# GpSimd stream: how the residual tile x1 is saved into x1b at the start of each tile's second half

A Trainium2 kernel in raw Bass, reviewed for correctness before it was run.

## The reference

~~~python
import numpy as np
import jax
import jax.numpy as jnp
def _softmax(x, axis=-1):
    return jax.nn.softmax(x, axis=axis)
def _gelu(x):
    return jax.nn.gelu(x, approximate=True)
def _silu(x):
    return jax.nn.silu(x)
def _sigmoid(x):
    return jax.nn.sigmoid(x)
def _layernorm(x, axis=-1, eps=1e-05):
    m = jnp.mean(x, axis=axis, keepdims=True)
    v = jnp.var(x, axis=axis, keepdims=True)
    return (x - m) / jnp.sqrt(v + eps)
def _scatter_add(tgt, idx, src, axis=0):
    return tgt.at[idx].add(src)
def _segment_sum(src, seg, n):
    return jax.ops.segment_sum(src, seg, n)
kernel_name = 'mk_sandwich_d1_jaxref_r4_c14b80'
def setup_inputs(seed: int=0):
    np.random.seed(seed)
    _w = jnp.asarray
    def _L0_attn_setup():
        import jax, jax.numpy as jnp
        import numpy as np
        D_MODEL = 256
        N_HEADS = 16
        HEAD_DIM = D_MODEL // N_HEADS
        MAX_LEN = 512
        BATCH = 2
        SEQ = 512
        key = jax.random.key(seed)
        ks = jax.random.split(key, 10)
        s = 1.0 / np.sqrt(D_MODEL)
        inp = {'x': jax.random.normal(ks[0], (BATCH, SEQ, D_MODEL), dtype=jnp.float32), 'Wq': jax.random.uniform(ks[1], (D_MODEL, D_MODEL), jnp.float32, -s, s), 'bq': jax.random.uniform(ks[2], (D_MODEL,), jnp.float32, -s, s), 'Wk': jax.random.uniform(ks[3], (D_MODEL, D_MODEL), jnp.float32, -s, s), 'bk': jax.random.uniform(ks[4], (D_MODEL,), jnp.float32, -s, s), 'Wv': jax.random.uniform(ks[5], (D_MODEL, D_MODEL), jnp.float32, -s, s), 'bv': jax.random.uniform(ks[6], (D_MODEL,), jnp.float32, -s, s), 'Wo': jax.random.uniform(ks[7], (D_MODEL, D_MODEL), jnp.float32, -s, s), 'bo': jax.random.uniform(ks[8], (D_MODEL,), jnp.float32, -s, s), 'rel_emb': jax.random.normal(ks[9], (MAX_LEN * 2 - 1, HEAD_DIM), dtype=jnp.float32)}
        return inp
    _L0_attn_in = _L0_attn_setup()
    def _L0_ffn_setup():
        import jax, jax.numpy as jnp
        import numpy as np
        B, S, D = (8, 1024, 256)
        E, R, K = (6, 16, 2)
        key = jax.random.key(seed)
        ks = jax.random.split(key, 9)
        sc = 0.02
        return {'x': jax.random.normal(ks[0], (B, S, D), jnp.float32), 'base_W': jax.random.normal(ks[1], (D, D), jnp.float32) * sc, 'base_b': jax.random.normal(ks[2], (D,), jnp.float32) * sc, 'shared_A': jax.random.normal(ks[3], (R, D), jnp.float32) * sc, 'shared_B': jax.random.normal(ks[4], (D, R), jnp.float32) * sc, 'routed_A': jax.random.normal(ks[5], (E, R, D), jnp.float32) * sc, 'routed_B': jax.random.normal(ks[6], (E, D, R), jnp.float32) * sc, 'router_W': jax.random.normal(ks[7], (E, D), jnp.float32) * sc, 'router_b': jax.random.normal(ks[8], (E,), jnp.float32) * sc}
    _L0_ffn_in = _L0_ffn_setup()
    _d = {'L0_attn_x': _L0_attn_in['x'], 'L0_attn_Wq': _L0_attn_in['Wq'], 'L0_attn_bq': _L0_attn_in['bq'], 'L0_attn_Wk': _L0_attn_in['Wk'], 'L0_attn_bk': _L0_attn_in['bk'], 'L0_attn_Wv': _L0_attn_in['Wv'], 'L0_attn_bv': _L0_attn_in['bv'], 'L0_attn_Wo': _L0_attn_in['Wo'], 'L0_attn_bo': _L0_attn_in['bo'], 'L0_attn_rel_emb': _L0_attn_in['rel_emb'], 'L0_ffn_base_W': _L0_ffn_in['base_W'], 'L0_ffn_base_b': _L0_ffn_in['base_b'], 'L0_ffn_shared_A': _L0_ffn_in['shared_A'], 'L0_ffn_shared_B': _L0_ffn_in['shared_B'], 'L0_ffn_routed_A': _L0_ffn_in['routed_A'], 'L0_ffn_routed_B': _L0_ffn_in['routed_B'], 'L0_ffn_router_W': _L0_ffn_in['router_W'], 'L0_ffn_router_b': _L0_ffn_in['router_b']}
    _x0 = _d['L0_attn_x']
    _d['L0_attn_x'] = jax.random.normal(jax.random.fold_in(jax.random.key(seed), 1), (16, 1024, 256), dtype=_x0.dtype)
    del _x0
    return _d
def reference(L0_attn_x, L0_attn_Wq, L0_attn_bq, L0_attn_Wk, L0_attn_bk, L0_attn_Wv, L0_attn_bv, L0_attn_Wo, L0_attn_bo, L0_attn_rel_emb, L0_ffn_base_W, L0_ffn_base_b, L0_ffn_shared_A, L0_ffn_shared_B, L0_ffn_routed_A, L0_ffn_routed_B, L0_ffn_router_W, L0_ffn_router_b):
    def _L0_attn_ref(x, Wq, bq, Wk, bk, Wv, bv, Wo, bo, rel_emb):
        import jax, jax.numpy as jnp
        import numpy as np
        D_MODEL = 256
        N_HEADS = 16
        HEAD_DIM = D_MODEL // N_HEADS
        MAX_LEN = 512
        BATCH = 2
        SEQ = 512
        B, L, _ = x.shape
        def lin(x, W, b):
            return jnp.einsum('bld,ed->ble', x, W) + b
        def split_heads(t):
            return t.reshape(B, L, N_HEADS, HEAD_DIM).transpose(0, 2, 1, 3)
        q = split_heads(lin(x, Wq, bq))
        k = split_heads(lin(x, Wk, bk))
        v = split_heads(lin(x, Wv, bv))
        r = jnp.arange(L)
        idx = r[None, :] - r[:, None] + (MAX_LEN - 1)
        rel = rel_emb[idx]
        qk = jnp.einsum('bhld,bhrd->bhlr', q, k) / np.sqrt(HEAD_DIM)
        qk = qk + jnp.einsum('bhld,lrd->bhlr', q, rel)
        att = jax.nn.softmax(qk, axis=-1)
        out = jnp.einsum('bhlr,bhrd->bhld', att, v)
        out = out.transpose(0, 2, 1, 3).reshape(B, L, D_MODEL)
        return lin(out, Wo, bo)
    def _L0_ffn_ref(x, base_W, base_b, shared_A, shared_B, routed_A, routed_B, router_W, router_b):
        import jax, jax.numpy as jnp
        import numpy as np
        B, S, D = (8, 1024, 256)
        E, R, K = (6, 16, 2)
        base_out = jax.lax.stop_gradient(jnp.einsum('bsi,oi->bso', x, base_W) + base_b)
        shared_out = jnp.einsum('bsr,or->bso', jnp.einsum('bsi,ri->bsr', x, shared_A), shared_B)
        logits = jnp.einsum('bsi,ei->bse', x, router_W) + router_b
        gate = jax.nn.softmax(logits, axis=-1)
        topk_w, topk_i = jax.lax.top_k(gate, K)
        sparse_w = jnp.sum(jax.nn.one_hot(topk_i, E, dtype=gate.dtype) * topk_w[..., None], axis=-2)
        sparse_w = sparse_w / (jnp.sum(sparse_w, axis=-1, keepdims=True) + 1e-06)
        h = jnp.einsum('bsi,eri->bser', x, routed_A)
        routed_outs = jnp.einsum('bser,eor->bseo', h, routed_B)
        routed_out = jnp.einsum('bseo,bse->bso', routed_outs, sparse_w)
        return base_out + shared_out + routed_out
    x = L0_attn_x
    x = x + _layernorm(_L0_attn_ref(_layernorm(x, axis=-1), L0_attn_Wq, L0_attn_bq, L0_attn_Wk, L0_attn_bk, L0_attn_Wv, L0_attn_bv, L0_attn_Wo, L0_attn_bo, L0_attn_rel_emb), axis=-1)
    x = x + _layernorm(_L0_ffn_ref(_layernorm(x, axis=-1), L0_ffn_base_W, L0_ffn_base_b, L0_ffn_shared_A, L0_ffn_shared_B, L0_ffn_routed_A, L0_ffn_routed_B, L0_ffn_router_W, L0_ffn_router_b), axis=-1)
    return x
_drawn_inputs = setup_inputs
def setup_inputs(seed=0):
    import zlib
    import numpy as np
    out = dict(_drawn_inputs(seed))
    spreads = {}
    factors = {}
    for name, (base, spread) in spreads.items():
        noise = np.random.default_rng([zlib.crc32(name.encode()), seed]).standard_normal(out[name].shape)
        drawn = base * np.exp(spread * noise) if base else spread * noise
        out[name] = jnp.asarray(drawn.astype(out[name].dtype))
    for name, factor in factors.items():
        out[name] = (out[name] * factor).astype(out[name].dtype)
    return out
~~~

## The kernel before

This version passed the check below.

Parts that the change does not touch are left out, as marked.

~~~python
from contextlib import ExitStack
import numpy as np
import concourse.bass as bass
from concourse import mybir
B, L, D = 16, 1024, 256
H, HD = 16, 16
MAX_LEN = 512
NREL = 2 * MAX_LEN - 1
E, R = 6, 16
P = 128
NT = B * L // P
TPB = L // P
JC = L // P
NJP = JC // 2
IW = 32
NI = P // IW
NG = NJP * NI
ROWS = 96
SPLIT = (0, 0, 1)
SPLIT_ST = (0, 1, 0)
TWC = 3 * P
NU = 2 * L
NA = R + E * R
NH = NA + E
EPS = 1e-5
NBUF = 3
def buffer(t, g):
    return (t * NG + g) % NBUF
def sandwich_kernel(nc, x, wqT, bq, wkT, bk, wvT, bv, woT, bo, relT, baseT, base_b,
                    shAT, shBT, roAT, roBT, rtT, rtb, out):
    f32, f16 = mybir.dt.float32, mybir.dt.float16
    ALU = mybir.AluOpType
    ACT = mybir.ActivationFunctionType
    AX = mybir.AxisListType
    qk_s = nc.dram_tensor("qk_s", (2, 2, B + 1, D, L), f16, kind="Internal").ap()
    v_s = nc.dram_tensor("v_s", ((B + 1) * TPB, P, H * 32), f32, kind="Internal").ap()
    t_s = nc.dram_tensor("t_s", (2, HD, NU + 1), f16, kind="Internal").ap()
    tw_s = nc.dram_tensor("tw_s", (ROWS, NU), f16, kind="Internal").ap()
    ctx = ExitStack()
    with ctx:
        def sb(name, shape, dt=f32):
            return ctx.enter_context(nc.sbuf_tensor(name, shape, dt))
        def sem(name):
            return ctx.enter_context(nc.semaphore(name))
# ... lines 45 to 108 left out
        yn = sb("yn", [P, D])
        x1 = sb("x1", [P, D])
        x1b = sb("x1b", [P, D])
        xn1 = sb("xn1", [P, D])
        x1T = sb("x1T", [P, 2, P])
# ... lines 114 to 149 left out
        sc = ctx.enter_context(nc.psum_tensor("sc", [P, 6, 512], f32))
        pw = ctx.enter_context(nc.psum_tensor("pw", [P, 512], f32))
        pm = ctx.enter_context(nc.psum_tensor("pm", [P, 512], f32))
# ... lines 153 to 230 left out
        N_CONST = 20 * 16
# ... lines 232 to 273 left out
            sp.wait_ge(s_tst, 32)
            for s in range(2):
                for k, part in enumerate(SPLIT_ST):
                    r = (3 * s + k) * HD
                    sp.dma_start(tw_s[r:r + HD, :], t_s[part, :, 1 - s:1 - s + NU]).then_inc(s_tws, 16)
            sp.wait_ge(s_tws, 6 * 16)
            def load_window(it, jp):
                u = (TPB - 1) * P - it * P + 2 * P * jp
                sp.dma_start(tw[:, jp, :], tw_s[:, bass.ds(u, TWC)] if not isinstance(u, int)
                             else tw_s[:, u:u + TWC]).then_inc(s_tw[jp], 16)
            def load_raw(b, it):
                for s in range(2):
                    for k, part in enumerate(SPLIT):
                        r = (3 * s + k) * HD
                        src = qk_s[part, 0, b].rearrange("(h d) t -> d h t", d=HD)
                        sp.dma_start(raw[r:r + HD, :, :], src[:, :, it * P:it * P + P] if isinstance(it, int)
                                     else src[:, :, bass.ds(it * P, P)]).then_inc(s_raw, 16)
            def load_keys(b, jp):
                for s in range(2):
                    for k, part in enumerate(SPLIT_ST):
                        r = (3 * s + k) * HD
                        src = qk_s[part, 1, b].rearrange("(h s d) t -> s d h t", s=2, d=HD)
                        j = 2 * P * jp
                        sp.dma_start(ks[r:r + HD, :, j:j + 2 * P], src[s, :, :, j:j + 2 * P])\
                          .then_inc(s_ks[jp], 16)
            def load_values(b, jp):
                n = b * TPB + 2 * jp
                src = v_s[n:n + 2] if isinstance(n, int) else v_s[bass.ds(n, 2)]
                sp.dma_start(vs[:, 2 * jp:2 * jp + 2, :, :].rearrange("p c h d -> p c (h d)"),
                             src.rearrange("c p f -> p c f")).then_inc(s_vs[jp], 16)
            def after(sem, value):
                sp.wait_ge(sem, value)
                sp.sem_inc(s_step, 1)
            def tile(b, it, att, proj, a, bb, new=False, last=False, end=False, wrap=False, first=False):
                t = b * TPB + it
                n = t + TPB
                if att:
                    if not first:
                        after(s_scores, t * NG)
                        load_window(it, NJP - 1)
                        if new:
                            after(s_qkst, n * 64)
                            load_keys(b, NJP - 1)
                    after(s_mask, t * NI + NI)
                    if last:
                        load_raw(b + 1, 0)
                    else:
                        load_raw(b, it + 1)
                if a:
                    after(s_x1, t - 1)
                    row = (t - 1) * P
                    sp.dma_start(xr[:, :], x[row:row + P, :] if isinstance(row, int)
                                 else x[bass.ds(row, P), :]).then_inc(s_xr, 16)
                if new:
                    after(s_pv, t * NJP)
                    after(s_vst, n * 16)
                    load_values(b, NJP - 1)
                if att and not end:
                    nit = 0 if last else it + 1
                    after(s_scores, t * NG + NI)
                    load_window(nit, 0)
                    if last:
                        load_keys(b + 1, 0)
                if proj:
                    after(s_xn, n + 2)
                    row = it * P if wrap else (n + 2) * P
                    sp.dma_start(xin[:, :], x[row:row + P, :] if isinstance(row, int)
                                 else x[bass.ds(row, P), :]).then_inc(s_x, 16)
                if last and not end:
                    after(s_pv, t * NJP + 1)
                    load_values(b + 1, 0)
                if att and not end:
                    after(s_scores, t * NG + 2 * NI)
                    load_window(nit, 1)
                    if last:
                        load_keys(b + 1, 1)
                if proj:
                    after(s_qks, n + 1)
                    for part, src in ((0, qkh), (1, qkl)):
                        for sel in range(2):
                            dst = qk_s[part, sel, b + 1].rearrange("(c p) t -> p c t", p=P)
                            sp.dma_start(dst[:, :, it * P:it * P + P] if isinstance(it, int)
                                         else dst[:, :, bass.ds(it * P, P)],
                                         src[:, 2 * sel:2 * sel + 2, :]).then_inc(s_qkst, 16)
                if last and not end:
                    after(s_pv, t * NJP + 2)
                    load_values(b + 1, 1)
                if att and not end:
                    after(s_scores, t * NG + 3 * NI)
                    load_window(nit, 2)
                    if last:
                        load_keys(b + 1, 2)
                if proj:
                    after(s_v, n + 1)
                    dst = v_s[n] if isinstance(n, int) else v_s[bass.ds(n, 1)].rearrange("a p f -> (a p) f")
                    sp.dma_start(dst, vpad[:, :, :].rearrange("p h d -> p (h d)")).then_inc(s_vst, 16)
                if last and not end:
                    after(s_pv, t * NJP + 3)
                    load_values(b + 1, 2)
                if bb:
                    after(s_res, t - 1)
                    row = (t - 2) * P
                    sp.dma_start(out[row:row + P, :] if isinstance(row, int)
                                 else out[bass.ds(row, P), :], res[:, :]).then_inc(s_out, 16)
            tile(-1, 0, False, True, False, False)
            with sp.Fori(1, TPB) as it:
                tile(-1, it, False, True, False, False)
            for jp in range(NJP):
                load_window(0, jp)
            sp.wait_ge(s_qkst, TPB * 64)
            load_raw(0, 0)
            load_keys(0, 0)
            sp.wait_ge(s_vst, TPB * 16)
            load_values(0, 0)
            for jp in range(1, NJP):
                load_keys(0, jp)
                load_values(0, jp)
            tile(0, 0, True, True, False, False, first=True)
            tile(0, 1, True, True, True, False)
            with sp.Fori(2, TPB - 1) as it:
                tile(0, it, True, True, True, True)
            tile(0, TPB - 1, True, True, True, True, last=True)
            def batch(b, wrap=False, turn=False, end=False):
                tile(b, 0, True, True, True, True, new=True, wrap=wrap)
                with sp.Fori(1, TPB - 1 - turn) as it:
                    tile(b, it, True, True, True, True, wrap=wrap)
                if turn:
                    tile(b, TPB - 2, True, True, True, True, wrap=True)
                tile(b, TPB - 1, True, True, True, True, last=True, end=end, wrap=wrap or turn)
            with sp.Fori(1, B - 2) as b:
                batch(b)
            batch(B - 2, turn=True)
            batch(B - 1, wrap=True, end=True)
            tile(B, 0, False, False, True, True)
            tile(B, 1, False, False, False, True)
            sp.wait_ge(s_out, NT * 16 + 16)
            sp.wait_ge(s_x, (NT + TPB + 1) * 16)
            sp.wait_ge(s_qkst, (NT + TPB) * 64)
            sp.wait_ge(s_vst, (NT + TPB) * 16)
        @block.gpsimd
        def _(pool):
            g = nc.gpsimd
            g.memset(ident[:, :], 1.0)
            g.memset(ident16[:, :], 1.0)
            g.memset(ones16[:, :], 1.0)
            g.memset(mask_h[:, :, :], 1.0)
            g.memset(mask_q[:, :, :], 1.0)
            g.memset(mask_r[:, :, :], 1.0)
            g.memset(tri[:, :, :], 1.0)
            g.memset(mhalf[:, :], -0.5)
            g.memset(eps[:, :], EPS)
            g.memset(one[:, :], 1.0)
            g.memset(vpad[:, :, :], 1.0)
            g.memset(nmm[:, :, :], 0.0)
            pool.drain()
            def keep(v, op, base, pattern, mult):
                g.affine_select(out=v, in_=v, compare_op=op, fill=0.0, base=base, pattern=pattern,
                                channel_multiplier=mult)
            keep(ident[:, :], ALU.is_equal, 0, [[-1, P]], 1)
            keep(ident16[:, :], ALU.is_equal, 0, [[-1, H]], 1)
            keep(ones16[:, :], ALU.is_ge, H - 1, [[0, P]], -1)
            keep(mask_h[:, :, :], ALU.is_equal, 0, [[-1, H], [0, IW]], 1)
            half = ROWS // 2
            q4 = mask_q[:, :, :].rearrange("p (h s) i -> p h s i", s=2)
            r4 = mask_r[:, :, :].rearrange("p h (i s) -> p h i s", s=2)
            keep(q4[:, :, 0, :], ALU.is_ge, half - 1, [[0, H // 2], [0, IW]], -1)
            keep(q4[:, :, 1, :], ALU.is_ge, -half, [[0, H // 2], [0, IW]], 1)
            keep(r4[:, :, :, 0], ALU.is_ge, half - 1, [[0, H], [0, IW // 2]], -1)
            keep(r4[:, :, :, 1], ALU.is_ge, -half, [[0, H], [0, IW // 2]], 1)
            keep(tri[:, :, :], ALU.is_gt, 0, [[1, E], [-1, E]], 0)
            pool.drain().then_inc(s_cpool, 1)
            def mask(i):
                src = raw[:, :, i * IW:(i + 1) * IW]
                g.tensor_tensor(qm[:, i, :, :], src, mask_q[:, :, :], ALU.mult)
                g.tensor_tensor(rm[:, i, :, :, :].rearrange("p i h s -> p h i s"),
                                src.rearrange("p h (i s) -> p h i s", s=2),
                                mask_r[:, :, :].rearrange("p h (i s) -> p h i s", s=2),
                                ALU.mult).then_inc(s_mask, 1)
            def rstd(dst, mv, ve):
                g.tensor_tensor(ve[:, :], mv[:, 1:2], eps[:, :], ALU.add)
                pool.drain()
                return g.tensor_tensor(dst[:, :], ve[:, :], mhalf[:, :], ALU.pow)
            def split(two, whole, inc):
                g.tensor_tensor(two[0], whole, ones_like(whole), ALU.mult)
                pool.drain()
                g.tensor_tensor(two[1], whole, two[0], ALU.subtract).then_inc(inc, 1)
            def ones_like(x):
                return one[0:x.shape[0], :].to_broadcast(tuple(x.shape))
            def flat(x):
                return x.rearrange("p c i -> p (c i)")
            def tile(t, n, att, proj, a, b, ph=None):
                if att:
                    if isinstance(t, int) and t == 0:
                        pool.wait_ge(s_raw, 96)
                        for i in range(NI - 1):
                            mask(i)
                    pool.wait_ge(s_scores, t * NG)
                    mask(NI - 1)
                if b:
                    pool.wait_ge(s_x1T, t - 1)
                    pool.drain()
                    g.tensor_copy(x1b[:, :], x1[:, :])
                if proj:
                    pool.wait_ge(s_mv0, n + 2)
                    rstd(rs0, mv0, ve0).then_inc(s_rs0, 1)
                if a:
                    pool.wait_ge(s_wst, t)
                    pool.wait_ge(s_part, t * NJP)
                    g.tensor_tensor(wp[:, :, :, :].rearrange("p j h d -> p (j h) d"),
                                    parts[:, :, :, :].rearrange("p j h d -> p (j h) d"),
                                    wst[:, :, :].rearrange("p j (h a) -> p (j h) a", a=1)
                                    .to_broadcast((P, NJP * H, 17)), ALU.mult).then_inc(s_wp, 1)
                    pool.drain()
                    wf = wp[:, :, :, :].rearrange("p j h d -> p (j h d)")
                    o2 = osum2[:, :, :, :].rearrange("p j h d -> p (j h d)")
                    n2 = 2 * H * 17
                    g.tensor_tensor(o2, wf[:, 0:n2], wf[:, n2:2 * n2], ALU.add)
                    pool.drain()
                    g.tensor_tensor(osum[:, :, :].rearrange("p h d -> p (h d)"), o2[:, 0:n2 // 2],
                                    o2[:, n2 // 2:n2], ALU.add).then_inc(s_osum, 1)
                if proj:
                    pool.wait_ge(s_qkf, n + 1)
                    g.tensor_tensor(qkb[:, :, :], qkf[:, :, :],
                                    b_qk[:, :].rearrange("p (e a) -> p e a", a=1).to_broadcast((P, 4, P)), ALU.add)
                    pool.drain()
                    pool.wait_ge(s_qkst, n * 64)
                    split([flat(qkh[:, :, :]), flat(qkl[:, :, :])], flat(qkb[:, :, :]), s_qks)
                if proj:
                    pool.wait_ge(s_vst, n * 16)
                    pool.wait_ge(s_vf, n + 1)
                    g.tensor_tensor(vpad[:, :, 0:HD], vf[:, :].rearrange("p (h d) -> p h d", d=HD),
                                    b_v[:, :].rearrange("p (h d) -> p h d", d=HD), ALU.add).then_inc(s_v, 1)
                if a:
                    pool.wait_ge(s_y0, t)
                    g.tensor_tensor(y[:, :], y0[:, :], b_o[:, :], ALU.add).then_inc(s_y, 1)
                if b:
                    pool.wait_ge(s_y20, t - 1)
                    g.tensor_tensor(y2[:, :], y20[:, :], b_base[:, :], ALU.add).then_inc(s_y2, 1)
                if a:
                    pool.wait_ge(s_mv1, t)
                    rstd(rs1, mv1, ve1).then_inc(s_rs1, 1)
                if b:
                    pool.wait_ge(s_mv3, t - 1)
                    rstd(rs3, mv3, ve3).then_inc(s_rs3, 1)
                if a:
                    pool.wait_ge(s_xr, t * 16)
                    pool.wait_ge(s_yn, t)
                    g.tensor_tensor(x1[:, :], yn[:, :], xr[:, :], ALU.add).then_inc(s_x1, 1)
                if att:
                    pool.wait_ge(s_raw, t * 96 + 192)
                    pool.wait_ge(s_scores, t * NG + NG - NI + 1)
                    mask(0)
                if a:
                    pool.wait_ge(s_mv2, t)
                    rstd(rs2, mv2, ve2).then_inc(s_rs2, 1)
                if att:
                    for i in range(1, NI - 1):
                        pool.wait_ge(s_scores, t * NG + NG - NI + i + 1)
                        mask(i)
                if b:
                    pool.wait_ge(s_y2n, t - 1)
                    pool.wait_ge(s_out, (t - 1) * 16)
                    g.tensor_tensor(res[:, :], y2n[:, :], x1b[:, :], ALU.add).then_inc(s_res, 1)
            pool.wait_ge(s_mv0, 1)
            rstd(rs0, mv0, ve0).then_inc(s_rs0, 1)
            passes(pool, tile)
        @block.tensor
        def _(pe):
            mm = nc.tensor.matmul
            pe.wait_ge(s_const, N_CONST)
            pe.wait_ge(s_cpool, 1)
            pe.wait_ge(s_cdve, 1)
            def scores(g, c, buf):
                jp, i = divmod(g, NI)
                bank = sc[:, 2 * buf + c, :]
                out3 = bank.rearrange("p (h i) -> p h i", i=IW)
                j = (2 * jp + c) * P
                for h in range(H // 2):
                    last = mm(bank[:, 2 * h * IW:(2 * h + 2) * IW], ks[:, h, j:j + P],
                              qm[:, i, 2 * h:2 * h + 2, :].rearrange("p h i -> p (h i)"),
                              start=(h == 0), stop=False, skip_group_check=True)
                for k in range(IW // 2):
                    u = P - 1 - (i * IW + 2 * k) + c * P
                    last = mm(out3[:, :, 2 * k:2 * k + 2], tw[:, jp, u:u + P], rm[:, i, k, :, :],
                              start=False, stop=False, skip_group_check=True)
                return last
            def transpose_max(g_count):
                pe.wait_ge(s_rmax, g_count)
                nc.tensor.transpose(p_max, r2[:, :], ident[:, :]).then_inc(s_maxT, 1)
            def shift(buf, g_count):
                pe.wait_ge(s_nm, g_count)
                for c in range(2):
                    last = mm(sc[:, 2 * buf + c, :], ones16[:, :],
                              nmm[:, :, :].rearrange("p h i -> p (h i)"),
                              start=False, stop=True, skip_group_check=True)
                last.then_inc(s_shift, 1)
            def pv(jp, half):
                for col in (2 * half, 2 * half + 1):
                    for c in range(2):
                        for q in range(4):
                            h = 4 * col + q
                            last = mm(pw[32 * q:32 * q + 32, col * P:(col + 1) * P], vs[:, 2 * jp + c, h, :],
                                      prob[:, jp % 2, c, h, :], start=(c == 0), stop=(c == 1))
                return last
            def transpose_parts(stage):
                pe.wait_ge(s_ot, stage + 1)
                for col in range(4):
                    last = nc.tensor.transpose(pw[:, col * P:(col + 1) * P], ot[:, col, :], ident[:, :])
                last.then_inc(s_ott, 1)
            def transpose2(dst, src):
                for c in range(2):
                    last = nc.tensor.transpose(dst[:, c * P:(c + 1) * P], src[:, c * P:(c + 1) * P],
                                               ident[:, :])
                return last
            def product(dst, *pairs):
                for m, (lhs, rhs) in enumerate(pairs):
                    last = mm(dst, lhs, rhs, start=(m == 0), stop=(m == len(pairs) - 1))
                return last
            def both(lhs, rhs, cols=slice(None)):
                return [(lhs[:, c, cols], rhs[:, c, :]) for c in range(2)]
            def mixed(t, g, att, a, b):
                jp, k = divmod(g, NI)
                if k == 1 and (a if jp == 0 else att):
                    mm(p_n[:, 0:H], nm[:, (jp - 1) % 2, :], ident16[:, :], start=True, stop=True)\
                        .then_inc(s_nmtp, 1)
                    return s_nmt, t * NJP + jp
                if g == 0 and b:
                    pe.wait_ge(s_xn1, t - 1)
                    transpose2(p_t, xn1).then_inc(s_x1Tp, 1)
                    return s_x1T, t - 1
                if g == 3 and b:
                    pe.wait_ge(s_x1T, t - 1)
                    product(p_t[:, 0:NH], *both(x1T, w_a)).then_inc(s_hp, 1)
                    return s_hf, t - 1
                if g == 8 and a:
                    pe.wait_ge(s_o, t)
                    transpose2(p_t, o[:, :, :].rearrange("p h d -> p (h d)")).then_inc(s_oTp, 1)
                    return s_oT, t
                if g == 11 and a:
                    pe.wait_ge(s_oT, t)
                    product(p_t, *both(oT, w_o)).then_inc(s_wo, 1)
                    return s_y0, t
                if g == 10 and b:
                    pe.wait_ge(s_hw, t - 1)
                    nc.tensor.transpose(p_n[0:NA, :], hw[:, :], ident[:, :]).then_inc(s_hTp, 1)
                    return s_hT, t - 1
                if g == 12 and b:
                    pe.wait_ge(s_hT, t - 1)
                    product(p_t, *both(x1T, w_base), (hT[:, :], w_b[:, :]))\
                        .then_inc(s_y2p, 1)
                    return s_y20, t - 1
                return None
            def wide(t, n, g, att, proj, a):
                jp, k = divmod(g, NI)
                if k and (a if jp == 0 else att):
                    pj = (jp - 1) % NJP
                    if k == 1:
                        pe.wait_ge(s_exp, t * NG + g - 1)
                        pe.wait_ge(s_vs[pj], batch_of(t - 1 if jp == 0 else t) * 16 + 16)
                        if proj and jp < 3:
                            pe.wait_ge((s_xT, s_qkf, s_vf)[jp], n + 1)
                        else:
                            pe.wait_ge(s_part, t * NJP + jp - 1)
                        pv(pj, 0)
                    elif k == 2:
                        pv(pj, 1).then_inc(s_pv, 1)
                    else:
                        transpose_parts(t * NJP + jp - 1)
                if k == 0 and jp < 3 and proj:
                    if a if jp == 0 else att:
                        pe.wait_ge(s_part, t * NJP + jp - 1)
                    elif jp == 0:
                        pe.wait_ge(s_vf, n)
                    if jp == 0:
                        pe.wait_ge(s_xn, n + 1)
                        transpose2(pw[:, 0:2 * P], xn).then_inc(s_xTp, 1)
                    elif jp == 1:
                        pe.wait_ge(s_xT, n + 1)
                        for m, w in enumerate((w_q, w_k)):
                            for e in range(2):
                                last = product(pw[:, (2 * m + e) * P:(2 * m + e + 1) * P],
                                               *both(w, xT, slice(e * P, (e + 1) * P)))
                        last.then_inc(s_qkp, 1)
                    else:
                        pe.wait_ge(s_qkf, n + 1)
                        product(pw[:, 0:D], *both(xT, w_v)).then_inc(s_vp, 1)
            def tile(t, n, att, proj, a, b, ph=None):
                read = None
                for g in range(NG):
                    jp, k = divmod(g, NI)
                    old = a if g == 0 else att
                    if att:
                        if k == 0:
                            pe.wait_ge(s_tw[jp], t * 16 + 16)
                            pe.wait_ge(s_ks[jp], batch_of(t) * 96 + 96)
                        if jp == 0:
                            pe.wait_ge(s_mask, t * NI + k + 1)
                        free = t * NG + g - NBUF + 1
                        if not (isinstance(free, int) and free <= 0):
                            pe.wait_ge(s_exp, free)
                        scores(g, 0, buffer(ph, g))
                    if read is not None:
# ... lines 676 to 692 left out
        def _(act):
            A = nc.scalar.activation
# ... lines 695 to 768 left out
        def _(dve):
            v = nc.vector
            def stats(st, mv, src):
                v.bn_stats(st[:, :], src)
                dve.drain()
                return v.bn_aggr(mv[:, :], st[:, :])
            def normal(dst, src, mv, rs):
                return v.tensor_scalar(dst, src, mv[:, 0:1], rs[:, 0:1], ALU.subtract, ALU.mult)
            dve.wait_ge(s_const, N_CONST)
            stats(st0, mv0, xin[:, :]).then_inc(s_mv0, 1)
            v.tensor_scalar(w_k[:, :, :], w_k[:, :, :], HD ** -0.5, None, ALU.mult)
            v.tensor_scalar(b_qk[:, 2:4], b_qk[:, 2:4], HD ** -0.5, None, ALU.mult).then_inc(s_cdve, 1)
            dve.drain()
            dve.wait_ge(s_rs0, 1)
            normal(xn[:, :], xin[:, :], mv0, rs0).then_inc(s_xn, 1)
# ... lines 784 to 786 left out
            v.tensor_copy(tf[:, 1 + MAX_LEN + NREL:NU + 1],
                          relf[:, NREL - 1:NREL].to_broadcast((HD, NU - MAX_LEN - NREL)))
            dve.drain()
            v.tensor_copy(th[:, :], tf[:, :]).then_inc(s_tsplit, 1)
            dve.drain()
            v.tensor_tensor(tl[:, :], tf[:, :], th[:, :], ALU.subtract).then_inc(s_tsplit, 1)
            dve.wait_ge(s_cpool, 1)
            def maxima(buf, count):
                dve.wait_ge(s_scores, count)
                v.tensor_reduce(r1[:, :], sc[:, 2 * buf:2 * buf + 2, :].rearrange("p c (h i) -> p (c h) i", i=IW),
                                axis=AX.X, op=ALU.max, apply_transpose=True)
                dve.drain()
                v.tensor_tensor(r2[:, :], r1[:, 0:H], r1[:, H:2 * H], ALU.max).then_inc(s_rmax, 1)
            def spread(g, count):
# ... lines 801 to 803 left out
                v.tensor_reduce(part, p_max.rearrange("h (q i) -> h i q", i=IW), axis=AX.X, op=ALU.max,
                                negate=True).then_inc(s_nmr, 1)
                dve.drain()
                v.tensor_tensor(nmm[0:H, :, :], part.rearrange("h (a i) -> h a i", a=1)
                                .to_broadcast((H, H, IW)), mask_h[:, :, :], ALU.mult).then_inc(s_nm, 1)
            def side(g, t, n, proj, a, b):
                if g == 1 and a:
                    dve.wait_ge(s_nmt, t * NJP)
                    v.tensor_reduce(nmin[:, :], nmt[:, :, :].rearrange("p j h -> p h j"), axis=AX.X,
                                    op=ALU.min)
                    dve.drain()
                    v.tensor_tensor(dm[:, :, :], nmin[:, :].rearrange("p (a h) -> p a h", a=1)
                                    .to_broadcast((P, NJP, H)), nmt[:, :, :], ALU.subtract).then_inc(s_dm, 1)
# ... lines 817 to 823 left out
                if g == 4 and b:
                    dve.wait_ge(s_hf, t - 1)
                    v.tensor_tensor(lg[:, :], hf[:, NA:NH], b_rt[:, :], ALU.add)
                    dve.drain()
                    v.tensor_reduce(nlm[:, :], lg[:, :], axis=AX.X, op=ALU.max, negate=True).then_inc(s_lg, 1)
                if g == 5 and b:
                    dve.wait_ge(s_eg, t - 1)
                    v.reciprocal(rg[:, :], gsum[:, :])
                    dve.drain()
                    v.tensor_scalar(gate[:, :], eg[:, :], rg[:, 0:1], None, ALU.mult)
                    ge = gate[:, :].rearrange("p (e a) -> p e a", a=1).to_broadcast((P, E, E))
                    gf = gate[:, :].rearrange("p (a f) -> p a f", a=1).to_broadcast((P, E, E))
                    dve.drain()
                    v.tensor_tensor(ceq[:, :, :], gf, ge, ALU.is_equal)
                    v.tensor_tensor(cgt[:, :, :], gf, ge, ALU.is_gt)
                if g == 6 and b:
                    dve.drain()
                    v.tensor_tensor(ceqt[:, :, :], ceq[:, :, :], tri[:, :, :], ALU.mult)
                    dve.drain()
                    v.tensor_tensor(cadd[:, :, :], cgt[:, :, :], ceqt[:, :, :], ALU.add)
                    dve.drain()
                    v.tensor_reduce(rank[:, :], cadd[:, :, :], axis=AX.X, op=ALU.add)
                if g == 7 and a:
                    dve.wait_ge(s_osum, t)
                    v.reciprocal(rden[:, :], osum[:, :, 16])
                    dve.drain()
                    v.tensor_tensor(o[:, :, :], osum[:, :, 0:HD], rden[:, :].rearrange("p (h a) -> p h a", a=1)
                                    .to_broadcast((P, H, HD)), ALU.mult).then_inc(s_o, 1)
                if g == 7 and b:
                    dve.drain()
                    v.scalar_tensor_tensor(out=sw[:, :], in0=rank[:, :], scalar=2.0, in1=gate[:, :],
                                           op0=ALU.is_lt, op1=ALU.mult)
                    v.tensor_copy(hw[:, 0:R], hf[:, 0:R])
                if g == 8 and b:
                    dve.drain()
                    v.tensor_reduce(ssum[:, :], sw[:, :], axis=AX.X, op=ALU.add)
                    dve.drain()
                    v.tensor_scalar(ssume[:, :], ssum[:, :], 1e-6, None, ALU.add)
                if g == 9 and b:
                    dve.drain()
                    v.reciprocal(rss[:, :], ssume[:, :])
                    dve.drain()
                    v.tensor_scalar(swn[:, :], sw[:, :], rss[:, 0:1], None, ALU.mult)
                    dve.drain()
                    v.tensor_tensor(hw[:, R:NA].rearrange("p (e r) -> p e r", r=R),
                                    hf[:, R:NA].rearrange("p (e r) -> p e r", r=R),
                                    swn[:, :].rearrange("p (e a) -> p e a", a=1).to_broadcast((P, E, R)),
                                    ALU.mult).then_inc(s_hw, 1)
                if g == 12 and a:
                    dve.wait_ge(s_y, t)
# ... lines 874 to 880 left out
                if g == 14 and a:
                    dve.wait_ge(s_x1, t)
                    stats(st2, mv2, x1[:, :]).then_inc(s_mv2, 1)
                if g == 14 and b:
                    dve.wait_ge(s_rs3, t - 1)
                    normal(y2n[:, :], y2[:, :], mv3, rs3).then_inc(s_y2n, 1)
                if g == 15 and a:
                    dve.wait_ge(s_rs2, t)
                    normal(xn1[:, :], x1[:, :], mv2, rs2).then_inc(s_xn1, 1)
            def tile(t, n, att, proj, a, b, ph=None):
                for g in range(NG):
# ... lines 892 to 897 left out
def kernel(**inputs):
# ... lines 899 to 917 left out
    for name, array in laid.items():
        arrays[name] = np.ascontiguousarray(array)
        aps[name] = nc.dram_tensor(name, arrays[name].shape, mybir.dt.from_np(arrays[name].dtype),
                                   kind="ExternalInput").ap()
    out = nc.dram_tensor("out", (B * L, D), mybir.dt.float32, kind="ExternalOutput").ap()
# ... lines 923 to 926 left out
~~~

## The change

The GpSimd program keeps a private copy of the residual `x1` in `x1b`, so that `x1` can be rewritten for the next tile while the FFN half of the older tile is still running. The copy is now a `tensor_tensor` multiply by a broadcast column of ones, the form that `split` already uses on this engine. The wait on `s_x1T` already shows that `x1` has landed and been consumed by the normalisation, so the explicit drain before the copy is dropped and the Pool queue keeps flowing.

~~~diff
--- before.py
+++ after.py
@@ -470,10 +470,9 @@
                     pool.wait_ge(s_scores, t * NG)
                     mask(NI - 1)
                 if b:
                     pool.wait_ge(s_x1T, t - 1)
-                    pool.drain()
-                    g.tensor_copy(x1b[:, :], x1[:, :])
+                    g.tensor_tensor(x1b[:, :], x1[:, :], ones_like(x1[:, :]), ALU.mult)
                 if proj:
                     pool.wait_ge(s_mv0, n + 2)
                     rstd(rs0, mv0, ve0).then_inc(s_rs0, 1)
                 if a:
~~~

## The check

The check is the build for the chip, then a run in the instruction-level simulator with its race detector on. The run must end, and the outputs must be finite and agree with the reference within bounds. The ways it can end:

A. it passes
B. a data race: two accesses to the same memory (SBUF, PSUM or DRAM) that nothing orders, a PSUM bank conflict among them
C. a semaphore race: a wait that different increments can meet, or an increment or clear that is not ordered with a wait and can change what the wait sees
D. deadlock or hang: instructions wait on each other for ever, whether the build finds the cycle, the simulator stops, or the run times out
E. NaN or inf turns up in an output or on the way
F. wrong values: finite, but they differ from the reference by more than the check allows
G. a read of memory that was never written or still holds another tile's data, or an access out of bounds
H. the build refuses the kernel: no space, an operand or instruction that the hardware rules do not allow, or a check of the builder such as low-precision accumulation
I. the chip stops the program with an error

## The review, before the run

**Values and shapes.** `ones_like(x1[:, :])` yields `one[0:128, :]` broadcast to (128, 256). `split` already builds the same operand for a (128, 512) view. `one` is memset to 1.0 and followed by `pool.drain()`. All operands are SBUF, start at partition 0, and multiplying by 1.0 is exact for this data. There is no shape, dtype, NaN or build concern.

**RAW on `x1`.** Pool writes `x1` in tile t-1 with `.then_inc(s_x1, 1)`.
- DVE waits `s_x1`, computes `mv2`, and later writes `xn1` and increments `s_xn1`.
- PE waits `s_xn1, t - 1`, transposes and increments `s_x1Tp`; the following stage raises `s_x1T`.
- Pool then waits `s_x1T, t - 1`.

The write is therefore complete before the copy reads it. `rstd(rs2, mv2, ve2)` also contains a drain after the `x1` write in the same tile. The removed drain was not needed for this hazard. Safe.

**WAR on `x1`.** The copy reads `x1` and the same tile later overwrites it. Drains in `rstd(rs1, ...)` and the `wp` chain stand between them. DVE's reads of `x1` are covered by the retained `s_x1T` wait. Safe.

**First trips.** `b` starts at t = 2 with a wait of `s_x1T >= 1`; tile 1 wrote `x1`. There is no uninitialised read.

**Semaphore counts.** The old `tensor_copy` carried no increment and neither does the new instruction. `s_res`, `s_out`, `s_x1T` and `s_mask` keep their counts, so no new deadlock or semaphore race appears.

**WAR on `x1b`: the doubtful place.** The reader is the last instruction of the previous tile with `b`: `g.tensor_tensor(res[:, :], y2n[:, :], x1b[:, :], ALU.add).then_inc(s_res, 1)`. The next tile writes `x1b` near its start. Taking t = 3:
- Tile 2 ends with the `res` add, which reads `x1b` and raises `s_res` to 1.
- Tile 3 runs `pool.wait_ge(s_scores, 48)`, then `mask(NI - 1)`, then `pool.wait_ge(s_x1T, 2)`, then the new write of `x1b`.

Neither wait covers the `res` add.
- `s_x1T = 2` descends from `s_rs2 = 2`, which Pool raised before the `res` add in program order.
- `s_scores = 48` is the end of tile 2's scores and does not depend on `s_res`.
- `s_res` is waited on only by the sync queue, in `after(s_res, t - 1)`. What that queue loads next is `s_tw[3]`, which PE needs only at g = 12 of tile 3, long after `s_x1T`.
- Pool's own `s_out` wait comes at the end of the tile, after the write.

The removed `pool.drain()` was thus the only explicit ordering between the `res` read and the next `x1b` write. The first drain left in the tile is inside `rstd(rs0, ...)`, after the write. In the tail there is no mask work either, so the two instructions are adjacent.

On silicon this may be harmless. Both operations are elementwise on the same partitions, and the Trainium skill's "GPSIMD Engine Reference" says each core finishes its share of one instruction before starting the next. The same page says consecutive Pool instructions are no barrier and completion only gates what waits on the semaphore. A detector that asks for a drain or a semaphore path between conflicting accesses would report this pair.

No visible same-engine WAR in the rest of the kernel goes without a drain or a transitive wait, so the version that passed gives no evidence that bare program order is accepted. The drain was also not needed for any RAW, which suggests it was there for this hazard. The remaining uncertainty is whether in-order issue on one engine counts as ordering for a read followed by a write. Values should be right either way.

The place that deserves the least trust is the `x1b` write against the previous tile's `res` add.

Chances: A 0.41, B 0.53, C 0.01, D 0.01, E 0.005, F 0.015, G 0.01, H 0.01, I 0.00.

Forecast: B

## The result

The version failed with a data race.

~~~text
RaceCondition: Single-core race (core 0)
WRITE(x1b) without proper synchronization with prior op READ(x1b) which is Pool instruction #147, but this WRITE is only synchronized with Pool instructions through #142.
Prior Instruction I-1722 :  PL TensorTensor wait:S[s_out]>=R[Pool_tmp_1719] out=[dt.float32@res_set:[[256, 128], [1, 256]]] in=[dt.float32@y2n_set:[[256, 128], [1, 256]], dt.float32@x1b_set:[[256, 128], [1, 256]]] op=AluOpType.add  update:S[s_res]++1
Current Instruction I-1731 :  PL TensorTensor wait:S[s_x1T]>=R[Pool_Pool_passes_fori_1631_i_snap_1635] out=[dt.float32@x1b_set:[[256, 128], [1, 256]]] in=[dt.float32@x1_set:[[256, 128], [1, 256]], dt.float32@one_set:[[1, 128], [0, 256]]] op=AluOpType.mult 
~~~

## The repair

A later version passed the same check. Against the failing version:

~~~diff
--- before.py
+++ after.py
@@ -464,18 +464,19 @@
             def tile(t, n, att, proj, a, b, ph=None):
                 if att:
                     if isinstance(t, int) and t == 0:
                         pool.wait_ge(s_raw, 96)
                         for i in range(NI - 1):
                             mask(i)
                     pool.wait_ge(s_scores, t * NG)
                     mask(NI - 1)
                 if b:
+                    pool.drain()
                     pool.wait_ge(s_x1T, t - 1)
                     g.tensor_tensor(x1b[:, :], x1[:, :], ones_like(x1[:, :]), ALU.mult)
                 if proj:
                     pool.wait_ge(s_mv0, n + 2)
                     rstd(rs0, mv0, ve0).then_inc(s_rs0, 1)
                 if a:
                     pool.wait_ge(s_wst, t)
                     pool.wait_ge(s_part, t * NJP)
                     g.tensor_tensor(wp[:, :, :, :].rearrange("p j h d -> p (j h) d"),
~~~

## Why

**The pair.** The prior read in the message is the last `if b:` block of the Pool `tile`: `g.tensor_tensor(res[:, :], y2n[:, :], x1b[:, :], ALU.add).then_inc(s_res, 1)`. The message shows it with its `s_out` wait and `s_res` update. The write is the new `g.tensor_tensor(x1b[:, :], x1[:, :], ones_like(x1[:, :]), ALU.mult)` of a following tile, carrying the `s_x1T` wait. This is write-after-read on one engine.

**Why the waits do not cover it.** Between the two, the Pool stream has `pool.wait_ge(s_scores, t * NG)`, the two instructions of `mask(NI - 1)`, and `pool.wait_ge(s_x1T, t - 1)`. `s_x1T` leads back as follows:
- PE transposes `xn1` after `s_xn1`.
- DVE writes `xn1` after `s_rs2`.
- Pool raises `s_rs2` in `rstd(rs2, mv2, ve2).then_inc(s_rs2, 1)`, earlier in the previous tile than the `res` add.

**The arithmetic of the message.** Count back from the `res` add, taken as Pool instruction #147, with waits not numbered.
- `mask(2)` is two instructions, #146 and #145.
- `mask(1)` is two, #144 and #143.
- The one before is the `pow` that ends `rstd(rs2, ...)`, which is #142.

This matches "only synchronized with Pool instructions through #142". The `s_x1T` wait proves the engine finished up to the `s_rs2` increment and nothing later. The numbering rule is inferred from this fit. Part of the `s_x1T` chain lies in lines left out, but the fit agrees with it.

**What the change removed.** The version before had `pool.drain()` between the wait and the copy, so the `res` add had finished before `x1b` was written. After the change, the first drain left in the tile is the one inside `rstd(rs0, mv0, ve0)`, which comes after the write. `s_res` does not help either: its visible waiter is the sync queue, in `after(s_res, t - 1)`, and nothing visible carries it back to Pool before this write.

**The repair.** Its only line is `pool.drain()`, placed before `pool.wait_ge(s_x1T, t - 1)`. Every earlier Pool instruction, the `res` add included, is then finished before the new write. Under the ordering rules the checker applies this is a cure: it adds real ordering rather than hiding an access. Moving the drain to the other side of the wait does not matter for this pair, since both places lie between the read and the write.

The `tensor_tensor` form by ones stays in the passing version. So the exchange of `tensor_copy` for a multiply is not by itself the fault.

**Not settled.** The trip of the loop is not given. The wait value is a register, so the write sits inside a `Fori`. Whether `tensor_copy` without the drain would have failed the same way is not run, though the ordering argument does not depend on the operation.

## On a chip

Probably only the checker objects: read and write are elementwise on the same 128 partitions, and the Trainium skill's "GPSIMD Engine Reference" says each core serves its own 16 partitions and starts the next instruction as soon as it finishes its share of the one before. That page's measured hazard is a read of partitions that a different core wrote, which is not this case; no run on a chip is shown.

## The review in hindsight

The review was right. The deciding step was to follow `s_x1T` back to its Pool ancestor: "`s_x1T = 2` descends from `s_rs2 = 2`, which Pool raised before the `res` add in program order." That is the #142 of the message. It then closed the other exits (`s_scores`, `s_res` by way of `s_tw[3]`, the next drain in `rstd(rs0, ...)`) and named the exact pair.

One statement went further than the text allows. "`s_res` is waited on only by the sync queue" is given as fact, while most of the scalar engine's program and parts of others are left out. The result agrees with it, but "no other visible waiter" was all that could be said.

The 0.41 left on a pass came from doubt whether in-order issue on one engine counts as ordering. The run answers that for a read followed by a write on Pool: it does not.

## What to carry to other kernels

When a drain is removed from an engine's stream, list every earlier access on that engine that it ordered, including reads at the end of the previous loop trip, and not only the producer of the value read next. For each, follow the remaining waits and drains back to the last instruction of the same engine that they prove finished; off TensorE, any compute instruction later in program order is still open to the race detector. On Pool, program order alone did not count as ordering for a write after a read, even with two other instructions between them.
